# A change to a kernel

A Trainium2 kernel in raw Bass. Each change is traced through the code before it is run; then its result is given, and at the end why.

## The inputs

From the reference program:

~~~python
kernel_name = 'mk_flamingo_gated_d1_seqx_r8_f0e491'
~~~

The reference program's inputs, by name, type and shape:

~~~text
x: float32 [4, 256, 256]
ctx_512: float32 [4, 256, 64]
g_xattn: float32 [1]
g_ffn: float32 [1]
L0_xattn_q_norm_w: float32 [256]
L0_xattn_k_norm_w: float32 [64]
L0_xattn_w_out: float32 [256, 256]
L0_ffn_wq: float32 [256, 2048]
L0_ffn_bq: float32 [2048]
L0_ffn_wk: float32 [256, 2048]
L0_ffn_bk: float32 [2048]
L0_ffn_wv: float32 [256, 2048]
L0_ffn_bv: float32 [2048]
L0_ffn_wo: float32 [2048, 256]
L0_ffn_bo: float32 [256]
L0_ffn_ln1_w: float32 [256]
L0_ffn_ln1_b: float32 [256]
L0_ffn_ln2_w: float32 [256]
L0_ffn_ln2_b: float32 [256]
L0_ffn_w_gate: float32 [256, 4]
L0_ffn_we1: float32 [4, 256, 256]
L0_ffn_be1: float32 [4, 256]
L0_ffn_we2: float32 [4, 256, 256]
L0_ffn_be2: float32 [4, 256]
~~~

## The kernel

This version passes the check below. Parts that the changes do not touch are left out, as marked.

~~~python
from contextlib import ExitStack
import numpy as np
import concourse.bass as bass
from concourse import mybir
F32 = mybir.dt.float32
F32R = mybir.dt.float32r
BF16 = mybir.dt.bfloat16
I32 = mybir.dt.int32
ALU = mybir.AluOpType
ACT = mybir.ActivationFunctionType
AX = mybir.AxisListType
P = 128
B, S, D = 4, 256, 256
NT = B * S // P
KT = D // P
XH, XG, XD = 16, 4, 16
XS = 8
XP = 12
VP = 32
TLAG, VLAG = 3, 5
H, HD = 16, 128
NP = H // 2
U = 2 * B
NU = NP * U
LEAD = 6
E, I, IT = 4, 256, 2
NE = E * IT
WE_CUT = (KT * E * I + NE * D) // NP
BIG = 1e30
EPS = 1e-5
RSQRT_SEED = 1597463007.0
C_ID, C_MASK, C_XCOS, C_XSIN, C_RCOSQ, C_RSINQ, C_RCOSK, C_RSINK, C_TIE = 0, 128, 384, 416, 448, 704, 960, 1216, 1472
C_END = 1488
B_BQ, B_BK, B_L1W, B_L1B, B_L2W, B_L2B, B_BE1, B_END = 0, 16, 32, 34, 36, 38, 40, 48
R_QW, R_KW, R_BO, R_GX, R_GF, R_END = 0, 256, 320, 576, 577, 578
W_Q, W_K, W_V = 0, 1, 2
def build_kernel(nc, x, ctx_in, cst, cols, rows, bv, wqkv, wo, w_out_t, w_gate, be2, we, out):
    with ExitStack() as stack:
        def sb(name, shape, dt=F32):
            return stack.enter_context(nc.sbuf_tensor(name, shape, dt))
        def ps(name, shape=(P, 512), dt=F32):
            return stack.enter_context(nc.psum_tensor(name, list(shape), dt))
        def sem(name):
            return stack.enter_context(nc.semaphore(name))
# ... lines 45 to 50 left out
        bv_sb = sb("bv_sb", [P, H * HD])
# ... lines 52 to 74 left out
        QT = room[:, 0:4 * NT * P].rearrange("p (c n) -> p c n", c=4)
# ... lines 76 to 78 left out
        V = sb("V", [P, NT, 256])
# ... lines 80 to 83 left out
        PR = probs[:, 0:2, :]
# ... lines 85 to 95 left out
        G = sb("G", [P, 2, 512])
        GH = o_parts[:, :, :].rearrange("p m (k n) -> p m k n", k=IT)
        GL = qk_parts[:, :, :].rearrange("p m (k n) -> p m k n", k=IT)
# ... lines 99 to 101 left out
        kpack = V[:, :, :].rearrange("p t n -> p (t n)").bitcast(BF16).rearrange("p (n s d) -> p n s d", s=XS, d=XD)
        qpack = bv_sb[:, :].bitcast(BF16).rearrange("p (x t h s d) -> p x t h s d", x=2, t=2, h=8, s=XS)
        kT = yacc[:, :, :].rearrange("p t n -> p (t n)").bitcast(BF16).rearrange("p (b g n) -> p b g n", b=B, g=XG)
        qT = qk_room[:, :, :].rearrange("p a n -> p (a n)").bitcast(BF16).rearrange("p (x t h n) -> p x t h n", x=2, t=2, h=8)
        v_slots = room[:, 0:NT * XG * VP].rearrange("p (n d) -> p n d", d=VP)
        oT = V[:, 0:2, :]
        WC = sb("WC", [P, 2, 2, P])
        WS = sb("WS", [P, 2, 2, P])
        qf, qf2, qr = G[:, 0, 0:256], G[:, 0, 256:512], G[:, 1, 0:256]
        on = sb("on", [P, 2, D])
# ... lines 112 to 114 left out
        WKC = sb("WKC", [P, 2, 64])
        WKS = sb("WKS", [P, 2, 64])
# ... lines 117 to 121 left out
        bank = [ps(f"bank{n}") for n in range(8)]
        S_B = bank[0:2]
        PT_B = bank[2:4]
        O_B = bank[4:6]
        ident = cst_sb[:, C_ID:C_ID + P]
        ident_bf = bf_sb[:, 0:P]
        mask_bf = bf_sb[:, P:2 * P]
        names = """d_x0 d_x1 d_x2 d_x3 d_ctx d_cst d_rope d_cols d_rows d_bv d_wout d_small d_wqkv d_wo d_we d_sw0 d_sw1 d_out
        bf_ready dve_seq pool_seq ssk_done wtab_ready va_ready qn_ready q_parts qpack_ready kpack_ready
        m6_pe m7_pe m6_free m7_free s_pe s_max st_pe s_exp pv_pe oT_ready o_pe o_done tanh_done
        nh_ready yacc_init hT_ready hH_ready h_ready we_half we_ready
        wqk_ready wqk_half wqk_bias wv_ready wv_half wo_ready wo_half b_recip c_gmax c_gexp c_gdiff chunk_pe chunk_f chunk_cos chunk_sw rope_done split_high split_low
        b_s b_max b_exp b_norm b_pt b_ptcopy b_pv b_oH b_oL b_wo b_yadd v_pe v_ready
        c_nh c_tr c_hT c_hH c_h c_logit c_comb c_combT_pe c_combT c_be c_init c_mid c_gelu c_gH c_gL c_exp_pe c_acc c_fin"""
        s = {n: sem(n) for n in names.split()}
        def wait(eng, name, value):
            eng.wait_ge(s[name], value)
        x_v = x.rearrange("b (t p) d -> p (b t) d", p=P)
        ctx_v = ctx_in.rearrange("b (t p) d -> p (b t) d", p=P)
        out_v = out.rearrange("b (t p) d -> p (b t) d", p=P)
        def piece(k):
            g, j = divmod(k, 3)
            return (g, 0, [4 * g + n for n in range(4)]) if j == 0 else (g, 1, [4 * g + 2 * (j - 1) + n for n in range(2)])
        def block_of(z):
            return ((0, 0), (0, 1), (1, 1))[z]
        M6, M7 = [("Q", 0, 0, 0), ("Q", 0, 0, 1)], [("K", b) for b in range(B)]
        for b in range(B):
            M6 += [("Q", b, 1, 0), ("Q", b, 1, 1)] + ([("OT", b - 1)] if b else [])
            M6 += [("Q", b + 1, 0, 0), ("Q", b + 1, 0, 1)] if b + 1 < B else []
            M7 += [("PJ", b), ("NT", b)]
        M6 += [("OT", B - 1)]
        m6 = {e: n for n, e in enumerate(M6)}
        m7 = {e: n for n, e in enumerate(M7)}
        NPX = XP * B
        def steps(eng, step, peeled=1):
            for j in range(U):
                step(0, j)
            with eng.Fori(1, NP - peeled) as i:
                for j in range(U):
                    step(i, j)
            for i in range(NP - peeled, NP):
                for j in range(U):
                    step(i, j)
            for j in range(4):
                step(NP, j)
        def unit(i, j, lag):
            if not isinstance(i, int):
                return True
            return 0 <= U * i + j - lag < NU
        def chunk_at(j):
            return (j + LEAD) % 4, (j + LEAD) // 4 % 2
        def v_event(i, j):
            return j % 2 == 1 and (not isinstance(i, int) or (i < NP and 2 < B * i + (j + 3) // 2 < B * NP))
        def to_split(c, g):
            v = QT[:, c, 512 * g:512 * (g + 1)]
            if c % 2:
                return (v, *(k_split[:, m, c // 2, 512 * g:512 * (g + 1)] for m in range(2)))
            return (v.rearrange("p (b t n) -> p b t n", b=2, t=2)[:, :, 1, :], *(q_split[:, m, c // 2, 2 * g:2 * g + 2, :] for m in range(2)))
        def roped_low(eng, n, c, g):
            eng.wait_ge(s["split_high"], n + 1)
            v, high, low = to_split(c, g)
            eng.tensor_tensor(low, v, high.bitcast(F32), ALU.subtract).then_inc(s["split_low"], 1)
        h2T = qk_room[:, :, :].rearrange("p a n -> p (a n)").rearrange("p (k n) -> p k n", k=KT)
        second_nh = (nh, on)
        def output_bank(m):
            return bank[5 if isinstance(m, int) and m == NU // 2 - 1 else 7]
        def out_bank(m, hf):
            return bank[(6, 2)[m % 2] + hf]
        bank_bf = [bank[n][:, :].bitcast(BF16) for n in (6, 7)]
        block = stack.enter_context(nc.Block())
        @block.sync
        def _(sp):
            for b in range(B):
                sp.dma_start(x_sb[:, 2 * b:2 * b + 2, :], x_v[:, 2 * b:2 * b + 2, :]).then_inc(s[f"d_x{b}"], 16)
                if b == 0:
                    sp.dma_start(cst_sb[:, 0:C_RCOSQ], cst[:, 0:C_RCOSQ]).then_inc(s["d_cst"], 16)
            sp.dma_start(cols_sb[:, :], cols).then_inc(s["d_cols"], 16)
            sp.dma_start(cst_sb[:, C_RCOSQ:C_END], cst[:, C_RCOSQ:C_END]).then_inc(s["d_rope"], 16)
            sp.dma_start(stg[:, :, :, :], wqkv[0]).then_inc(s["d_wqkv"], 16)
            sp.dma_start(stgo[:, :, :], wo[0]).then_inc(s["d_wo"], 16)
            sp.dma_start(w_out_sb[:, :, :], w_out_t).then_inc(s["d_wout"], 16)
            sp.dma_start(stge[:, :], we[0]).then_inc(s["d_we"], 16)
            sp.dma_start(w_gate_sb[:, :, :], w_gate).then_inc(s["d_small"], 16)
            sp.dma_start(be2_sb[:, :], be2).then_inc(s["d_small"], 16)
            sp.wait_ge(s["wv_ready"], 1)
            sp.wait_ge(s["wqk_ready"], 4)
            sp.dma_start(stg[:, :, :, :], wqkv[1]).then_inc(s["d_wqkv"], 16)
            sp.wait_ge(s["wo_ready"], 1)
            sp.dma_start(stgo[:, :, :], wo[1]).then_inc(s["d_wo"], 16)
            sp.wait_ge(s["m6_pe"], m6["Q", B - 1, 1, 1] + 1)
            sp.dma_start(bv_sb[:, :], bv.to_broadcast([P, H * HD])).then_inc(s["d_bv"], 16)
            def swap(n, q):
                sp.wait_ge(s["chunk_f"], n + 1)
                sp.dma_start(qk_sw[0:64, q, :], qk_f[64:128, q, :]).then_inc(s[f"d_sw{q}"], 16)
                sp.dma_start(qk_sw[64:128, q, :], qk_f[0:64, q, :]).then_inc(s[f"d_sw{q}"], 16)
            for n in range(LEAD):
                swap(n, n % 2)
            def step(i, j):
                if unit(i, j, -LEAD):
                    swap(U * i + j + LEAD, j % 2)
            steps(sp, step)
            for b in range(B):
                sp.wait_ge(s["c_fin"], b + 1)
                sp.dma_start(out_v[:, 2 * b:2 * b + 2, :], yacc[:, 2 * b:2 * b + 2, :]).then_inc(s["d_out"], 16)
            sp.wait_ge(s["d_out"], 16 * B)
        @block.gpsimd
        def _(pool):
            seq = [0]
            def link(ins):
                seq[0] += 1
                ins.then_inc(s["pool_seq"], 1)
                pool.wait_ge(s["pool_seq"], seq[0])
            link(pool.memset(room[:, 0:NT * XG * VP], 0.0))
            pool.memset(v_slots[:, :, XD:XD + 1], 1.0).then_inc(s["va_ready"], 1)
            pool.wait_ge(s["d_rows"], 16)
            pool.wait_ge(s["d_cst"], 16)
            for t in range(2):
                def table(col, heads):
                    return cst_sb[:, col + t * XD:col + (t + 1) * XD].unsqueeze(1).to_broadcast([P, heads, XD])
# ... lines 241 to 254 left out
                    last = pool.tensor_tensor(ws[:, :, 8:16], w[:, :, 0:8], sn[:, :, 8:16], ALU.mult)
            link(last)
            def prep(b, X):
                if X == 0:
                    pool.wait_ge(s["qn_ready"], b + 1)
                if b:
                    pool.wait_ge(s["m6_pe"], m6["Q", b - 1, X, 1] + 1)
                qv = qn[:, :, X * P:(X + 1) * P]
                q4 = qv.rearrange("p t (h d) -> p t h d", d=XD)
                g4 = qf2[:, :].rearrange("p (t h d) -> p t h d", t=2, d=XD)
                w4 = WS[:, X, :, :].rearrange("p t (h d) -> p t h d", d=XD)
                pool.tensor_tensor(qf[:, :].rearrange("p (t n) -> p t n", t=2), qv, WC[:, X, :, :], ALU.mult)
                for t in range(2):
# ... lines 268 to 280 left out
            def low_qk(c, p):
                r, k = divmod(c, 2)
                col = B_BQ + 16 * k + 2 * p + r
                pool.tensor_copy(qk_bias[:, c:c + 1], cols_sb[:, bass.ds(col, 1)]).then_inc(s["wqk_bias"], 1)
                pool.wait_ge(s["wqk_half"], 4 * p + c + 1)
                pool.tensor_tensor(wqkL[:, c], stg[:, k, :, r * HD:(r + 1) * HD], wqkH[:, c].bitcast(F32),
                                   ALU.subtract).then_inc(s["wqk_ready"], 1)
            def low_v(p):
                pool.wait_ge(s["wv_half"], p + 1)
                pool.tensor_tensor(wvL[:, :, :], stg[:, W_V, :, :], wvH[:, :, :].bitcast(F32), ALU.subtract).then_inc(s["wv_ready"], 1)
            def low_o(p):
                pool.wait_ge(s["wo_half"], p + 1)
                pool.tensor_tensor(woL[:, :, :], stgo[:, :, :], woH[:, :, :].bitcast(F32), ALU.subtract).then_inc(s["wo_ready"], 1)
            prep(0, 0)
            prep(0, 1)
            pool.wait_ge(s["d_ctx"], 16)
            for b in range(B):
                if b == 0:
                    pool.wait_ge(s["va_ready"], 1)
                pool.tensor_copy(v_slots[:, 2 * XG * b:2 * XG * (b + 1), 0:XD], ctx_sb[:, 2 * b:2 * b + 2, :].rearrange("p t (g d) -> p (t g) d", d=XD)).then_inc(s["va_ready"], 1)
            prep(1, 0)
            prep(1, 1)
# ... lines 303 to 305 left out
            prep(3, 1)
            pool.wait_ge(s["d_wqkv"], 16)
            pool.wait_ge(s["d_cols"], 16)
            for c in range(4):
                r, k = divmod(c, 2)
# ... lines 311 to 313 left out
            low_v(0)
            pool.wait_ge(s["d_wo"], 16)
            pool.tensor_copy(woH[:, :, :], stgo[:, :, :]).then_inc(s["wo_half"], 1)
            low_o(0)
            def hidden_low(b):
                pool.wait_ge(s["hH_ready"], b + 1)
                cut = slice(256 * b, 256 * (b + 1))
                pool.tensor_tensor(hL[:, :, cut], hT[:, :, :], hH[:, :, cut].bitcast(F32), ALU.subtract).then_inc(s["h_ready"], 1)
                pool.wait_ge(s["nh_ready"], b + 1)
                y = yacc[:, 2 * b:2 * b + 2, :]
                pool.tensor_tensor(y, y, rows_sb[:, R_BO:R_BO + D].unsqueeze(1).to_broadcast([P, 2, D]), ALU.add).then_inc(s["yacc_init"], 1)
            def rope_sin(sw_count, q, k):
                pool.wait_ge(s[f"d_sw{q}"], sw_count)
                col = C_RSINK if k else C_RSINQ
                v = qk_sw[:, q, :].rearrange("p (b t) -> p b t", b=2)
                pool.tensor_tensor(v, v, cst_sb[:, col:col + 256].unsqueeze(1).to_broadcast([P, 2, 256]), ALU.mult).then_inc(s["chunk_sw"], 1)
            for b in range(B - 1):
                hidden_low(b)
            pool.wait_ge(s["d_rope"], 16)
            for n in range(LEAD):
                rope_sin(32 * (n // 2 + 1), n % 2, n % 2)
# ... lines 335 to 356 left out
            def hidden_low2(b):
                pool.wait_ge(s["c_hH"], b + 1)
                cut = slice(256 * b, 256 * (b + 1))
                pool.tensor_tensor(hL[:, :, cut], h2T[:, :, cut], hH[:, :, cut].bitcast(F32), ALU.subtract).then_inc(s["c_h"], 1)
            def middle_low(n):
                pool.wait_ge(s["c_gH"], n + 1)
                pool.tensor_tensor(GL[:, (n // 2) % 2, n % 2, :], G[:, n % 2, :], GH[:, (n // 2) % 2, n % 2, :].bitcast(F32),
                                   ALU.subtract).then_inc(s["c_gL"], 1)
# ... lines 365 to 371 left out
        def _(act):
            act.dma_start(ctx_sb[:, :, :], ctx_v).then_inc(s["d_ctx"], 16)
            act.dma_start(rows_sb[:, :], rows.to_broadcast([P, R_END])).then_inc(s["d_rows"], 16)
            act.wait_ge(s["d_ctx"], 16)
            for t in range(NT):
                ins = act.activation(kf2[:, t, :], ctx_sb[:, t, :], ACT.Square, accum_out=small[:, 8 + t:9 + t])
                ins.then_inc(s["ssk_done"], 1)
            act.wait_ge(s["d_rows"], 16)
            act.activation(small[:, 96:98], rows_sb[:, R_GX:R_GX + 2], ACT.Tanh).then_inc(s["tanh_done"], 1)
            def q_evac(b, X, t):
                n = m6["Q", b, X, t]
                act.wait_ge(s["m6_pe"], n + 1)
                if b:
                    act.wait_ge(s["st_pe"], XP * (b - 1) + 6 * (X + 1))
                act.activation(qT[:, X, t, :, :].rearrange("p h n -> p (h n)"), bank_bf[0][:, :], ACT.Copy).then_inc(s["m6_free"], 1)
            def o_evac(b):
                act.wait_ge(s["m6_pe"], m6["OT", b] + 1)
                act.activation(onT[:, :, :, :].rearrange("p k t n -> p (k t n)"), bank[6][:, :], ACT.Copy).then_inc(s["m6_free"], 1)
            def h_high(b):
                act.wait_ge(s["hT_ready"], b + 1)
                act.activation(hH[:, :, 256 * b:256 * (b + 1)], hT[:, :, :], ACT.Copy).then_inc(s["hH_ready"], 1)
            def oT_evac(m):
                act.wait_ge(s["pv_pe"], 3 * m + 3)
                if m >= 2:
                    act.wait_ge(s["o_pe"], m - 1)
                act.activation(oT[:, m % 2, :], bank[4][:, 0:256], ACT.Copy).then_inc(s["oT_ready"], 1)
            def x_exp(p):
                act.wait_ge(s["st_pe"], p + 1)
                if p >= 4:
                    act.wait_ge(s["pv_pe"], p - 3)
                act.activation(probs[:, p % 4, :], PT_B[p % 2][:, :], ACT.Exp).then_inc(s["s_exp"], 1)
            q_evac(0, 0, 0)
            q_evac(0, 0, 1)
            for p in range(NPX + VLAG):
                b, k = divmod(p, XP)
                if p < NPX:
                    if k in (3, 4):
                        q_evac(b, 1, k - 3)
                    if k == 8 and b:
                        o_evac(b - 1)
                    if k in (9, 10) and b + 1 < B:
                        q_evac(b + 1, 0, k - 9)
                if TLAG <= p < NPX + TLAG:
                    x_exp(p - TLAG)
                if k == 7 and b >= 2:
                    h_high(b - 2)
                if p >= 7 and p % 3 == 1:
                    oT_evac((p - 7) // 3)
            h_high(B - 2)
            o_evac(B - 1)
            def chunk_out(n, q, c, guard):
                act.wait_ge(s["chunk_pe"], n + 1)
                if guard:
                    act.wait_ge(s["rope_done"], n - 1)
                act.activation(qk_f[:, q, :], O_B[q][:, :], ACT.Identity, bias=qk_bias[:, c:c + 1]).then_inc(s["chunk_f"], 1)
            def roped_high(n, c, g):
                act.wait_ge(s["rope_done"], n + 1)
                v, high, _ = to_split(c, g)
                act.activation(high, v, ACT.Copy).then_inc(s["split_high"], 1)
            act.wait_ge(s["wqk_bias"], 4)
            for n in range(LEAD):
# ... lines 433 to 437 left out
            def step(i, j):
                T = U * i + j
# ... lines 440 to 456 left out
                if unit(i, j, 1):
                    act.wait_ge(s["b_pt"], T)
                    if unit(i, j, 3):
                        act.wait_ge(s["b_pv"], T - 2)
                    act.activation(PTs[:, 1 - q, 0:384], bank[2][:, 0:384], ACT.Copy).then_inc(s["b_ptcopy"], 1)
                if unit(i, j, 2):
                    act.wait_ge(s["b_pv"], T - 1)
                    if unit(i, j, 6):
                        act.wait_ge(s["b_wo"], 4 * i + (j - 2) // 2 - 1)
                    act.activation(oH[:, ((j - 2) // 2) % 2, q, :], bank[3][:, 0:256], ACT.Copy).then_inc(s["b_oH"], 1)
                if unit(i, j, -LEAD):
                    roped_high(U * i + j + 4, j % 4, (j + 4) // 4 % 2)
                if more and j < 4:
                    if j == 0:
                        act.wait_ge(s["d_wqkv"], 16 * (i + 2))
                    r, k = divmod(j, 2)
                    act.activation(wqkH[:, j], stg[:, k, :, r * HD:(r + 1) * HD], ACT.Copy).then_inc(s["wqk_half"], 1)
                if j == 3 and not (isinstance(i, int) and (i == 0 or i >= NP)):
                    act.wait_ge(s["d_wo"], 16 * (i + 1))
                    act.wait_ge(s["b_wo"], 4 * i)
                    act.activation(woH[:, :, :], stgo[:, :, :], ACT.Copy).then_inc(s["wo_half"], 1)
                if more and j == 4:
                    act.wait_ge(s["v_pe"], 4 * i + 4)
# ... lines 480 to 494 left out
            def hidden_high2(b):
                act.wait_ge(s["c_hT"], b + 1)
                act.activation(hH[:, :, 256 * b:256 * (b + 1)], h2T[:, :, 256 * b:256 * (b + 1)], ACT.Copy).then_inc(s["c_hH"], 1)
# ... lines 498 to 519 left out
        def _(dve):
            seq = [0]
            def link(ins):
                seq[0] += 1
                ins.then_inc(s["dve_seq"], 1)
                dve.wait_ge(s["dve_seq"], seq[0])
            def rsqrt_seed(v, y, h):
                dve.tensor_scalar(y.bitcast(I32), v.bitcast(I32), -0.5, RSQRT_SEED, ALU.mult, ALU.add)
                link(dve.tensor_scalar(h, v, -0.5, None, ALU.mult))
            def rsqrt_step(h, y, t, n):
                if n <= 2:
                    for c in range(n):
                        ins = dve.tensor_scalar(t[:, c:c + 1], y[:, c:c + 1], y[:, c:c + 1], h[:, c:c + 1], ALU.mult, ALU.mult)
                    link(ins)
                else:
                    link(dve.tensor_tensor(t, y, y, ALU.mult))
                    link(dve.tensor_tensor(t, t, h, ALU.mult))
                link(dve.scalar_tensor_tensor(y, t, 1.5, y, ALU.add, ALU.mult))
            dve.wait_ge(s["d_cst"], 16)
            dve.tensor_copy(ident_bf, ident)
            dve.tensor_scalar(mask_bf, cst_sb[:, C_MASK + P:C_MASK + 2 * P], -1.0, None, ALU.mult).then_inc(s["bf_ready"], 1)
            SM = lambda a, n: small[:, a:a + n]
            q_scale = lambda n: 32 + n if n < 2 else 54 + n
            def stats(first, last):
                for t in range(first, last):
                    if t % 2 == 0:
                        dve.wait_ge(s[f"d_x{t // 2}"], 16)
                    ins = dve.bn_stats(bnst[:, t, :], x_sb[:, t, :])
                link(ins)
                for t in range(first, last):
                    ins = dve.bn_aggr(mv[:, t, :], bnst[:, t, :])
                link(ins)
# ... lines 552 to 558 left out
            def norm_q(b):
                if b:
                    dve.wait_ge(s["q_parts"], 2 * b)
                for t in range(2):
                    n = 2 * b + t
                    ins = dve.tensor_scalar(qn[:, t, :], x_sb[:, n, :], mv[:, n, 0:1], small[:, q_scale(n):q_scale(n) + 1], ALU.subtract, ALU.mult)
                ins.then_inc(s["qn_ready"], 1)
# ... lines 566 to 584 left out
            dve.tensor_copy(kpack[:, :, 3:6, :], kpack[:, :, 0:3, :])
            dve.tensor_copy(kpack[:, :, 6:8, :], kpack[:, :, 0:2, :]).then_inc(s["kpack_ready"], 1)
            def pack(b, X):
                dve.wait_ge(s["q_parts"], 2 * b + X + 1)
                v = qpack[:, X, :, :, :, :].rearrange("p t h s d -> p (t h) s d")
                dve.tensor_copy(v[:, :, 1, :], v[:, :, 0, :])
                dve.tensor_copy(v[:, :, 2, :], v[:, :, 0, :])
                dve.tensor_copy(v[:, :, 4, :], v[:, :, 3, :])
                dve.tensor_copy(v[:, :, 5, :], v[:, :, 3, :])
                dve.tensor_copy(v[:, :, 7, :], v[:, :, 6, :]).then_inc(s["qpack_ready"], 1)
            def k_out(b):
                dve.wait_ge(s["m7_pe"], m7["K", b] + 1)
                dve.tensor_copy(kT[:, b, :, :].rearrange("p g n -> p (g n)"), bank_bf[1][:, :]).then_inc(s["m7_free"], 1)
            k_out(0)
            pack(0, 0)
            stats(2, NT)
            k_out(1)
            link(dve.tensor_scalar(SM(48, 6), mv[:, 2:NT, 1], 1.0 + EPS, EPS * EPS, ALU.mult, ALU.add))
            rsqrt_seed(SM(48, 6), SM(56, 6), SM(124, 6))
            rsqrt_step(SM(124, 6), SM(56, 6), SM(130, 6), 6)
            k_out(2)
            rsqrt_step(SM(124, 6), SM(56, 6), SM(130, 6), 6)
            k_out(3)
            def norm_out(m):
                b, g = divmod(m, XG)
                dve.wait_ge(s["o_pe"], m + 1)
                if g == 0 and b:
                    dve.wait_ge(s["m6_pe"], m6["OT", b - 1] + 1)
                o = bank[5][:, 0:256].rearrange("p (t h d) -> p t h d", t=2, h=4)
                r = rden[:, m % 2, :, :]
                dve.reciprocal(r.unsqueeze(3), o[:, :, :, XD:XD + 1]).then_inc(s["o_done"], 1)
                dve.wait_ge(s["o_done"], 2 * m + 1)
                ins = dve.tensor_tensor(on[:, :, 64 * g:64 * (g + 1)].rearrange("p t (h d) -> p t h d", d=XD), o[:, :, :, 0:XD],
                                        r.unsqueeze(3).to_broadcast([P, 2, 4, XD]), ALU.mult)
                ins.then_inc(s["o_done"], 1)
            def residual(b, phase):
                v, y, h, w = SM(112, 4), SM(116, 4), SM(120, 4), SM(136, 4)
                xb = x_sb[:, 2 * b:2 * b + 2, :]
                if phase == 0:
                    dve.wait_ge(s["m7_pe"], m7["PJ", b] + 1)
                    dve.wait_ge(s["tanh_done"], 1)
                    ins = dve.scalar_tensor_tensor(xb.rearrange("p t n -> p (t n)"), bank[7][:, :], small[:, 96:97],
                                                   xb.rearrange("p t n -> p (t n)"), ALU.mult, ALU.add)
                    ins.then_inc(s["m7_free"], 1)
                if phase == 1:
                    dve.wait_ge(s["m7_free"], m7["PJ", b] + 1)
                    for t in range(2):
                        ins = dve.bn_stats(bnst[:, t, :], x_sb[:, 2 * b + t, :])
# ... lines 633 to 642 left out
                if phase == 5:
# ... lines 644 to 646 left out
                    if b:
                        dve.wait_ge(s["m7_pe"], m7["NT", b - 1] + 1)
                    for t in range(2):
                        n = 2 * b + t
                        ins = dve.tensor_scalar(nh[:, t, :], x_sb[:, n, :], mv[:, n, 0:1], y[:, 2 + t:3 + t], ALU.subtract, ALU.mult)
                    ins.then_inc(s["nh_ready"], 1)
            def affine(b, dst, bank_n, w, bias):
                for k in range(KT):
                    ins = dve.tensor_scalar(dst[:, k, :], bank[bank_n][:, 256 * k:256 * (k + 1)], cols_sb[:, w + k:w + k + 1],
                                            cols_sb[:, bias + k:bias + k + 1], ALU.mult, ALU.add)
                return ins
            def hidden_t(b):
                dve.wait_ge(s["m7_pe"], m7["NT", b] + 1)
                if b == 0:
                    dve.wait_ge(s["d_cols"], 16)
                else:
                    dve.wait_ge(s["h_ready"], b)
                ins = affine(b, hT, 7, B_L1W, B_L1B)
                ins.then_inc(s["m7_free"], 1)
                dve.wait_ge(s["m7_free"], m7["NT", b] + 1)
                dve.memset(small[:, 110:111], 0.0).then_inc(s["hT_ready"], 1)
            def x_max(p):
                b, k = divmod(p, XP)
                g, t, heads = piece(k)
                m, z = divmod(p, 3)
                a = (0, 4, 6)[z]
                dve.wait_ge(s["s_pe"], p + 1)
                if z == 0 and m >= 3:
                    dve.wait_ge(s["st_pe"], 3 * (m - 2))
                dve.tensor_reduce(nxm[:, m % 3, a:a + len(heads)], S_B[p % 2][:, :].rearrange("p (h n) -> p h n", h=len(heads)),
                                  AX.X, ALU.max, negate=True).then_inc(s["s_max"], 1)
# ... lines 678 to 700 left out
            def rope_cos(n, q, c, cols_):
                dve.wait_ge(s["chunk_f"], n + 1)
                col = C_RCOSK if c % 2 else C_RCOSQ
                dve.tensor_tensor(QT[:, c, cols_].rearrange("p (b t) -> p b t", b=2), qk_f[:, q, :].rearrange("p (b t) -> p b t", b=2),
                                  cst_sb[:, col:col + 256].unsqueeze(1).to_broadcast([P, 2, 256]), ALU.mult).then_inc(s["chunk_cos"], 1)
            def rope_add(n, q, c, cols_):
                dve.wait_ge(s["chunk_sw"], n + 1)
                dve.wait_ge(s["chunk_cos"], n + 1)
                dve.tensor_tensor(QT[:, c, cols_], QT[:, c, cols_], qk_sw[:, q, :], ALU.add).then_inc(s["rope_done"], 1)
            def v_out(m, b, p):
                dve.wait_ge(s["v_pe"], m + 1)
                bias = bv_sb[:, bass.ds(256 * p, 256)].unsqueeze(1).to_broadcast([P, 2, 256])
                dve.tensor_tensor(V[:, 2 * b:2 * b + 2, :], bank[6][:, :].rearrange("p (t n) -> p t n", t=2), bias, ALU.add).then_inc(s["v_ready"], 1)
# ... lines 714 to 759 left out
            def second_t(b):
                dve.wait_ge(s["c_tr"], b + 1)
                affine(b, h2T[:, :, 256 * b:256 * (b + 1)], 4, B_L2W, B_L2B).then_inc(s["c_hT"], 1)
            def o_low(T, j):
                dve.wait_ge(s["b_oH"], T - 1)
                h = oH[:, ((j - 2) // 2) % 2, j % 2, :]
                dve.tensor_tensor(oL[:, ((j - 2) // 2) % 2, j % 2, :], bank[3][:, 0:256], h.bitcast(F32), ALU.subtract).then_inc(s["b_oL"], 1)
            def maxima(i, j):
                T, q = U * i + j, j % 2
                dve.wait_ge(s["b_s"], T + 1)
                if unit(i, j, 2):
                    dve.wait_ge(s["b_exp"], 2 * (T - 1))
                dve.memset(small[:, 111:112], 0.0)
                dve.tensor_tensor_reduce(sm[:, q, 0:P], S_B[q][:, 0:P], cst_sb[:, C_MASK + P:C_MASK + 256], 1.0, 3e38,
                                         ALU.add, ALU.min, nm[:, q, 0:1])
                dve.tensor_tensor_reduce(sm[:, q, P:3 * P], S_B[q][:, P:3 * P], cst_sb[:, C_MASK:C_MASK + 256], 1.0, 3e38,
                                         ALU.add, ALU.min, nm[:, q, 1:2]).then_inc(s["b_max"], 1)
# ... lines 777 to 785 left out
            def step(i, j):
                T = U * i + j
# ... lines 788 to 888 left out
                        xb = x_sb[:, 2 * b:2 * b + 2, :].rearrange("p t n -> p (t n)")
                        dve.scalar_tensor_tensor(y, y, small[:, 97:98], xb, ALU.mult, ALU.add).then_inc(s["c_fin"], 1)
        @block.tensor
        def _(pe):
            pe.wait_ge(s["bf_ready"], 1)
            pe.wait_ge(s["d_cst"], 16)
            pe.wait_ge(s["kpack_ready"], 1)
            def k_turn(b):
                if b:
                    pe.wait_ge(s["m7_free"], b)
                for g in range(XG):
                    for t in range(2):
                        ins = pe.transpose(bank_bf[1][:, (2 * g + t) * P:(2 * g + t + 1) * P],
                                           kpack[:, (2 * b + t) * XG + g, :, :].rearrange("p s d -> p (s d)"), ident_bf)
                ins.then_inc(s["m7_pe"], 1)
            def q_turn(b, X, t):
                n = m6["Q", b, X, t]
                pe.wait_ge(s["qpack_ready"], 2 * b + X + 1)
                if n:
                    pe.wait_ge(s["m6_free"], n)
                for h in range(8):
                    ins = pe.transpose(bank_bf[0][:, h * P:(h + 1) * P], qpack[:, X, t, h, :, :].rearrange("p s d -> p (s d)"), ident_bf)
                ins.then_inc(s["m6_pe"], 1)
            def out_turn(b):
                n = m6["OT", b]
                pe.wait_ge(s["o_done"], 2 * XG * (b + 1))
                pe.wait_ge(s["m6_free"], n)
                for k in range(KT):
                    for t in range(2):
                        ins = pe.transpose(bank[6][:, (2 * k + t) * P:(2 * k + t + 1) * P], on[:, t, k * P:(k + 1) * P], ident)
                ins.then_inc(s["m6_pe"], 1)
            def out_project(b):
                n = m7["PJ", b]
                pe.wait_ge(s["m6_free"], m6["OT", b] + 1)
                pe.wait_ge(s["m7_free"], n)
                if b == 0:
                    pe.wait_ge(s["d_wout"], 16)
                for t in range(2):
                    for k in range(KT):
                        ins = pe.matmul(bank[7][:, 256 * t:256 * (t + 1)], onT[:, k, t, :], w_out_sb[:, k, :], start=(k == 0), stop=(k == 1))
                ins.then_inc(s["m7_pe"], 1)
            def norm_turn(b):
                n = m7["NT", b]
                pe.wait_ge(s["nh_ready"], b + 1)
                pe.wait_ge(s["m7_free"], n)
                for k in range(KT):
                    for t in range(2):
                        ins = pe.transpose(bank[7][:, (2 * k + t) * P:(2 * k + t + 1) * P], nh[:, t, k * P:(k + 1) * P], ident)
                ins.then_inc(s["m7_pe"], 1)
            def x_scores(p):
                b, k = divmod(p, XP)
                g, t, heads = piece(k)
                width = P * (t + 1)
                pe.wait_ge(s["m6_free"], m6["Q", b, k // 6, 1] + 1)
                if k == 0:
                    pe.wait_ge(s["m7_free"], b + 1)
                if p >= 2:
                    pe.wait_ge(s["s_max"], p - 1)
                for n, h in enumerate(heads):
                    pe.matmul(S_B[p % 2][:, n * width:(n + 1) * width], qT[:, h // 8, t, h % 8, :], kT[:, b, g, 0:width], start=True, stop=False)
                    ins = pe.matmul(S_B[p % 2][:, (n + 1) * width - P:(n + 1) * width], ident_bf, mask_bf, start=False, stop=True)
                ins.then_inc(s["s_pe"], 1)
            def x_turned(p):
                b, k = divmod(p, XP)
                m, z = divmod(p, 3)
                g, h = k // 3, 4 * (k // 3)
                kt, t = block_of(z)
                pe.wait_ge(s["s_max"], 3 * m + (1 if z == 0 else 3))
                if p >= 2:
                    pe.wait_ge(s["s_exp"], p - 1)
                by_head = PT_B[p % 2][:, :].rearrange("p (h n) -> p h n", h=4)
                pe.matmul(by_head, kT[:, b, g, kt * P:(kt + 1) * P], qT[:, h // 8, t, h % 8:h % 8 + 4, :], start=True, stop=False)
                if kt == t:
                    pe.matmul(by_head, mask_bf, ident_bf.unsqueeze(1).to_broadcast([P, 4, P]), start=False, stop=False)
                for n in range(4):
                    ins = pe.matmul(PT_B[p % 2][:, n * P:(n + 1) * P], nxm[:, m % 3, 4 * t + n:4 * t + n + 1].to_broadcast([P, P]), ident_bf,
                                    start=False, stop=(n == 3))
                ins.then_inc(s["st_pe"], 1)
            def x_values(p):
                b, k = divmod(p, XP)
# ... lines 969 to 979 left out
            def o_turn(m):
                pe.wait_ge(s["oT_ready"], m + 1)
                if m:
                    pe.wait_ge(s["o_done"], 2 * m)
                for t in range(2):
                    ins = pe.transpose(bank[5][:, t * P:(t + 1) * P], oT[:, m % 2, t * P:(t + 1) * P], ident)
                ins.then_inc(s["o_pe"], 1)
            k_turn(0)
            q_turn(0, 0, 0)
            k_turn(1)
            q_turn(0, 0, 1)
            k_turn(2)
            k_turn(3)
            for p in range(NPX + VLAG):
                b, k = divmod(p, XP)
                if p < NPX:
                    x_scores(p)
                    if k in (3, 4):
                        q_turn(b, 1, k - 3)
                    if k == 8 and b:
                        out_turn(b - 1)
                    if k == 9 and b:
                        out_project(b - 1)
                    if k in (9, 10) and b + 1 < B:
                        q_turn(b + 1, 0, k - 9)
                if TLAG <= p < NPX + TLAG:
                    x_turned(p - TLAG)
                if k == 5 and b >= 2:
                    norm_turn(b - 2)
                if p >= 9 and p % 3 == 0:
                    o_turn((p - 9) // 3)
# ... lines 1011 to 1013 left out
            def three(outp, pairs):
                n = 3 * len(pairs)
                m = 0
                for (aH, aL), (bH, bL) in pairs:
                    for l, r in ((aH, bL), (aL, bH), (aH, bH)):
                        ins = pe.matmul(outp, l, r, start=(m == 0), stop=(m == n - 1))
                        m += 1
                return ins
            def project_qk(n, q, c, g, guard):
                if guard:
                    pe.wait_ge(s["chunk_f"], n - 1)
                cut = slice(512 * g, 512 * (g + 1))
                three(O_B[q][:, :], [((wqkH[:, c, k, :], wqkL[:, c, k, :]), (hH[:, k, cut], hL[:, k, cut])) for k in range(KT)]).then_inc(s["chunk_pe"], 1)
            def project_v(m, b, guard):
                if guard:
                    pe.wait_ge(s["v_ready"], m)
                for t in range(2):
                    cut = slice((2 * b + t) * P, (2 * b + t + 1) * P)
                    ins = three(bank[6][:, 256 * t:256 * (t + 1)], [((hH[:, k, cut], hL[:, k, cut]), (wvH[:, k, :], wvL[:, k, :])) for k in range(KT)])
                ins.then_inc(s["v_pe"], 1)
# ... lines 1034 to 1036 left out
            project_qk(0, 0, 0, 0, False)
            o_turn(NPX // 3 - 1)
            out_turn(B - 1)
            project_qk(1, 1, 1, 0, False)
            out_project(B - 1)
            pe.wait_ge(s["wv_ready"], 1)
            pe.wait_ge(s["m6_free"], len(M6))
            project_v(0, 0, False)
            project_qk(2, 0, 2, 0, True)
            project_v(1, 1, True)
            project_qk(3, 1, 3, 0, True)
            norm_turn(B - 1)
            def scores(i, j):
                T = U * i + j
                b, r = j // 2, j % 2
                pe.wait_ge(s["split_low"], U * i + 4 * (j // 4) + 2 * r + 2)
                if unit(i, j, 2):
                    pe.wait_ge(s["b_max"], T - 1)
                first = slice(256 * b, 256 * b + P)
                pe.matmul(S_B[j % 2][:, 0:P], QT[:, 2 * r, first], QT[:, 2 * r + 1, first], start=True, stop=True)
                three(S_B[j % 2][:, P:3 * P], [([q_split[:, m, r, b, :] for m in range(2)],
                                                [k_split[:, m, r, 256 * b:256 * (b + 1)] for m in range(2)])]).then_inc(s["b_s"], 1)
            pe.wait_ge(s["h_ready"], 3)
            project_v(2, 2, True)
            pe.wait_ge(s["m7_free"], len(M7))
            pe.wait_ge(s["h_ready"], B)
            project_qk(4, 0, 0, 1, True)
            scores(0, 0)
            project_qk(5, 1, 1, 1, True)
            def step(i, j):
                T = U * i + j
# ... lines 1068 to 1108 left out
            def second_turn(b):
                pe.wait_ge(s["c_nh"], b + 1)
                if b:
                    pe.wait_ge(s["c_hT"], b)
                for k in range(KT):
                    for t in range(2):
                        ins = pe.transpose(bank[4][:, (2 * k + t) * P:(2 * k + t + 1) * P], second_nh[b % 2][:, t, k * P:(k + 1) * P], ident)
                ins.then_inc(s["c_tr"], 1)
            def step_and_turns(i, j):
                step(i, j)
                if isinstance(i, int) and i == NP and j in (1, 3):
                    second_turn(j // 2)
            steps(pe, step_and_turns)
            def middle_part(n, first, size):
                c, m = divmod(n, NE)
                cut = slice(512 * c + first, 512 * c + first + size)
                return three(bank[n % 2][:, first:first + size],
                             [((we1H[:, k, m * P:(m + 1) * P], we1L[:, k, m * P:(m + 1) * P]), (hH[:, k, cut], hL[:, k, cut])) for k in range(KT)])
            def middle(n):
                if n >= 2:
                    pe.wait_ge(s["c_gelu"], n - 1)
                if n == NE:
                    pe.wait_ge(s["c_h"], B)
                middle_part(n, 0, 512).then_inc(s["c_mid"], 1)
# ... lines 1133 to 1189 left out
    def angles(width):
        inv = f(1.0) / f(10000.0) ** (np.arange(0, width, 2, dtype=f) / f(width))
        a = np.arange(S, dtype=f)[:, None] * inv[None, :].astype(f)
        return np.cos(a).astype(f), np.sin(a).astype(f)
# ... lines 1194 to 1206 left out
def kernel(**inputs):
# ... lines 1208 to 1211 left out
    def kxn(m, n):
        return m.reshape(n, P, *m.shape[1:]).swapaxes(0, 1)
    def col(v):
        return v.reshape(-1, P).T
    def pairs(m):
        return m.reshape(KT, P, NP, 256).transpose(2, 1, 0, 3)
# ... lines 1218 to 1236 left out
    for name, v in arrays.items():
        args.append(nc.dram_tensor(name, v.shape, mybir.dt.from_np(v.dtype), kind="ExternalInput").ap())
    args.append(nc.dram_tensor("out_y", (B, S, D), F32, kind="ExternalOutput").ap())
# ... lines 1240 to 1243 left out
~~~

## The check

Each version is built for the chip and then run in the instruction-level simulator with its race detector on. The run must end, and the outputs must be finite and agree with the reference within bounds. A version can fail by a data race, a semaphore race, a deadlock, NaN or inf, wrong values, a read of memory that it has not written, or a refusal by the build. The simulator fills memory that was never written with NaN and refuses most reads of bytes that still belong to an earlier tile.

## Change 1, to the kernel above

~~~diff
--- before.py
+++ after.py
@@ -126,7 +126,7 @@
         ident = cst_sb[:, C_ID:C_ID + P]
         ident_bf = bf_sb[:, 0:P]
         mask_bf = bf_sb[:, P:2 * P]
-        names = """d_x0 d_x1 d_x2 d_x3 d_ctx d_cst d_rope d_cols d_rows d_bv d_wout d_small d_wqkv d_wo d_we d_sw0 d_sw1 d_out
+        names = """d_x0 d_x1 d_x2 d_x3 d_ctx d_cst d_rope d_cols d_rows d_bv d_wout d_small d_wqkv d_wo d_we d_sw0 d_sw1 d_kT d_qT d_out
         bf_ready dve_seq pool_seq ssk_done wtab_ready va_ready qn_ready q_parts qpack_ready kpack_ready
         m6_pe m7_pe m6_free m7_free s_pe s_max st_pe s_exp pv_pe oT_ready o_pe o_done tanh_done
         nh_ready yacc_init hT_ready hH_ready h_ready we_half we_ready
@@ -144,14 +144,12 @@
             return (g, 0, [4 * g + n for n in range(4)]) if j == 0 else (g, 1, [4 * g + 2 * (j - 1) + n for n in range(2)])
         def block_of(z):
             return ((0, 0), (0, 1), (1, 1))[z]
-        M6, M7 = [("Q", 0, 0, 0), ("Q", 0, 0, 1)], [("K", b) for b in range(B)]
+        M7 = [(e, b) for b in range(B) for e in ("PJ", "NT")]
+        m7 = {e: n for n, e in enumerate(M7)}
+        TURNS = [(0, 0)]
         for b in range(B):
-            M6 += [("Q", b, 1, 0), ("Q", b, 1, 1)] + ([("OT", b - 1)] if b else [])
-            M6 += [("Q", b + 1, 0, 0), ("Q", b + 1, 0, 1)] if b + 1 < B else []
-            M7 += [("PJ", b), ("NT", b)]
-        M6 += [("OT", B - 1)]
-        m6 = {e: n for n, e in enumerate(M6)}
-        m7 = {e: n for n, e in enumerate(M7)}
+            TURNS += [(b, 1)] + ([(b + 1, 0)] if b + 1 < B else [])
+        q_turned = {e: 32 * (n + 1) for n, e in enumerate(TURNS)}
         NPX = XP * B
         def steps(eng, step, peeled=1):
             for j in range(U):
@@ -187,7 +185,6 @@
             return bank[5 if isinstance(m, int) and m == NU // 2 - 1 else 7]
         def out_bank(m, hf):
             return bank[(6, 2)[m % 2] + hf]
-        bank_bf = [bank[n][:, :].bitcast(BF16) for n in (6, 7)]
         block = stack.enter_context(nc.Block())
         @block.sync
         def _(sp):
@@ -203,12 +200,26 @@
             sp.dma_start(stge[:, :], we[0]).then_inc(s["d_we"], 16)
             sp.dma_start(w_gate_sb[:, :, :], w_gate).then_inc(s["d_small"], 16)
             sp.dma_start(be2_sb[:, :], be2).then_inc(s["d_small"], 16)
+            def k_turn(b):
+                for t in range(2):
+                    n = XG * (2 * b + t)
+                    sp.dma_start_transpose(kT[:, b, :, t * P:(t + 1) * P], kpack[:, n:n + XG, :, :].rearrange("p g s d -> p (g s d)")).then_inc(s["d_kT"], 16)
+            sp.wait_ge(s["kpack_ready"], 1)
+            k_turn(0)
+            for n, (b, X) in enumerate(TURNS):
+                sp.wait_ge(s["qpack_ready"], 2 * b + X + 1)
+                if b:
+                    sp.wait_ge(s["st_pe"], XP * (b - 1) + 6 * (X + 1))
+                for t in range(2):
+                    sp.dma_start_transpose(qT[:, X, t, :, :], qpack[:, X, t, :, :, :].rearrange("p h s d -> p (h s d)")).then_inc(s["d_qT"], 16)
+                if n == 0:
+                    for later in range(1, B):
+                        k_turn(later)
             sp.wait_ge(s["wv_ready"], 1)
             sp.wait_ge(s["wqk_ready"], 4)
             sp.dma_start(stg[:, :, :, :], wqkv[1]).then_inc(s["d_wqkv"], 16)
             sp.wait_ge(s["wo_ready"], 1)
             sp.dma_start(stgo[:, :, :], wo[1]).then_inc(s["d_wo"], 16)
-            sp.wait_ge(s["m6_pe"], m6["Q", B - 1, 1, 1] + 1)
             sp.dma_start(bv_sb[:, :], bv.to_broadcast([P, H * HD])).then_inc(s["d_bv"], 16)
             def swap(n, q):
                 sp.wait_ge(s["chunk_f"], n + 1)
@@ -258,7 +269,7 @@
                 if X == 0:
                     pool.wait_ge(s["qn_ready"], b + 1)
                 if b:
-                    pool.wait_ge(s["m6_pe"], m6["Q", b - 1, X, 1] + 1)
+                    pool.wait_ge(s["d_qT"], q_turned[b - 1, X])
                 qv = qn[:, :, X * P:(X + 1) * P]
                 q4 = qv.rearrange("p t (h d) -> p t h d", d=XD)
                 g4 = qf2[:, :].rearrange("p (t h d) -> p t h d", t=2, d=XD)
@@ -378,14 +389,8 @@
                 ins.then_inc(s["ssk_done"], 1)
             act.wait_ge(s["d_rows"], 16)
             act.activation(small[:, 96:98], rows_sb[:, R_GX:R_GX + 2], ACT.Tanh).then_inc(s["tanh_done"], 1)
-            def q_evac(b, X, t):
-                n = m6["Q", b, X, t]
-                act.wait_ge(s["m6_pe"], n + 1)
-                if b:
-                    act.wait_ge(s["st_pe"], XP * (b - 1) + 6 * (X + 1))
-                act.activation(qT[:, X, t, :, :].rearrange("p h n -> p (h n)"), bank_bf[0][:, :], ACT.Copy).then_inc(s["m6_free"], 1)
             def o_evac(b):
-                act.wait_ge(s["m6_pe"], m6["OT", b] + 1)
+                act.wait_ge(s["m6_pe"], b + 1)
                 act.activation(onT[:, :, :, :].rearrange("p k t n -> p (k t n)"), bank[6][:, :], ACT.Copy).then_inc(s["m6_free"], 1)
             def h_high(b):
                 act.wait_ge(s["hT_ready"], b + 1)
@@ -400,17 +405,11 @@
                 if p >= 4:
                     act.wait_ge(s["pv_pe"], p - 3)
                 act.activation(probs[:, p % 4, :], PT_B[p % 2][:, :], ACT.Exp).then_inc(s["s_exp"], 1)
-            q_evac(0, 0, 0)
-            q_evac(0, 0, 1)
             for p in range(NPX + VLAG):
                 b, k = divmod(p, XP)
                 if p < NPX:
-                    if k in (3, 4):
-                        q_evac(b, 1, k - 3)
                     if k == 8 and b:
                         o_evac(b - 1)
-                    if k in (9, 10) and b + 1 < B:
-                        q_evac(b + 1, 0, k - 9)
                 if TLAG <= p < NPX + TLAG:
                     x_exp(p - TLAG)
                 if k == 7 and b >= 2:
@@ -592,24 +591,17 @@
                 dve.tensor_copy(v[:, :, 4, :], v[:, :, 3, :])
                 dve.tensor_copy(v[:, :, 5, :], v[:, :, 3, :])
                 dve.tensor_copy(v[:, :, 7, :], v[:, :, 6, :]).then_inc(s["qpack_ready"], 1)
-            def k_out(b):
-                dve.wait_ge(s["m7_pe"], m7["K", b] + 1)
-                dve.tensor_copy(kT[:, b, :, :].rearrange("p g n -> p (g n)"), bank_bf[1][:, :]).then_inc(s["m7_free"], 1)
-            k_out(0)
             pack(0, 0)
             stats(2, NT)
-            k_out(1)
             link(dve.tensor_scalar(SM(48, 6), mv[:, 2:NT, 1], 1.0 + EPS, EPS * EPS, ALU.mult, ALU.add))
             rsqrt_seed(SM(48, 6), SM(56, 6), SM(124, 6))
             rsqrt_step(SM(124, 6), SM(56, 6), SM(130, 6), 6)
-            k_out(2)
             rsqrt_step(SM(124, 6), SM(56, 6), SM(130, 6), 6)
-            k_out(3)
             def norm_out(m):
                 b, g = divmod(m, XG)
                 dve.wait_ge(s["o_pe"], m + 1)
                 if g == 0 and b:
-                    dve.wait_ge(s["m6_pe"], m6["OT", b - 1] + 1)
+                    dve.wait_ge(s["m6_pe"], b)
                 o = bank[5][:, 0:256].rearrange("p (t h d) -> p t h d", t=2, h=4)
                 r = rden[:, m % 2, :, :]
                 dve.reciprocal(r.unsqueeze(3), o[:, :, :, XD:XD + 1]).then_inc(s["o_done"], 1)
@@ -892,36 +884,20 @@
         def _(pe):
             pe.wait_ge(s["bf_ready"], 1)
             pe.wait_ge(s["d_cst"], 16)
-            pe.wait_ge(s["kpack_ready"], 1)
-            def k_turn(b):
+            def out_turn(b):
+                pe.wait_ge(s["o_done"], 2 * XG * (b + 1))
                 if b:
-                    pe.wait_ge(s["m7_free"], b)
-                for g in range(XG):
-                    for t in range(2):
-                        ins = pe.transpose(bank_bf[1][:, (2 * g + t) * P:(2 * g + t + 1) * P],
-                                           kpack[:, (2 * b + t) * XG + g, :, :].rearrange("p s d -> p (s d)"), ident_bf)
-                ins.then_inc(s["m7_pe"], 1)
-            def q_turn(b, X, t):
-                n = m6["Q", b, X, t]
-                pe.wait_ge(s["qpack_ready"], 2 * b + X + 1)
-                if n:
-                    pe.wait_ge(s["m6_free"], n)
-                for h in range(8):
-                    ins = pe.transpose(bank_bf[0][:, h * P:(h + 1) * P], qpack[:, X, t, h, :, :].rearrange("p s d -> p (s d)"), ident_bf)
-                ins.then_inc(s["m6_pe"], 1)
-            def out_turn(b):
-                n = m6["OT", b]
-                pe.wait_ge(s["o_done"], 2 * XG * (b + 1))
-                pe.wait_ge(s["m6_free"], n)
+                    pe.wait_ge(s["m6_free"], b)
                 for k in range(KT):
                     for t in range(2):
                         ins = pe.transpose(bank[6][:, (2 * k + t) * P:(2 * k + t + 1) * P], on[:, t, k * P:(k + 1) * P], ident)
                 ins.then_inc(s["m6_pe"], 1)
             def out_project(b):
                 n = m7["PJ", b]
-                pe.wait_ge(s["m6_free"], m6["OT", b] + 1)
-                pe.wait_ge(s["m7_free"], n)
-                if b == 0:
+                pe.wait_ge(s["m6_free"], b + 1)
+                if b:
+                    pe.wait_ge(s["m7_free"], n)
+                else:
                     pe.wait_ge(s["d_wout"], 16)
                 for t in range(2):
                     for k in range(KT):
@@ -939,9 +915,10 @@
                 b, k = divmod(p, XP)
                 g, t, heads = piece(k)
                 width = P * (t + 1)
-                pe.wait_ge(s["m6_free"], m6["Q", b, k // 6, 1] + 1)
+                if k % 6 == 0:
+                    pe.wait_ge(s["d_qT"], q_turned[b, k // 6])
                 if k == 0:
-                    pe.wait_ge(s["m7_free"], b + 1)
+                    pe.wait_ge(s["d_kT"], 32 * (b + 1))
                 if p >= 2:
                     pe.wait_ge(s["s_max"], p - 1)
                 for n, h in enumerate(heads):
@@ -984,24 +961,14 @@
                 for t in range(2):
                     ins = pe.transpose(bank[5][:, t * P:(t + 1) * P], oT[:, m % 2, t * P:(t + 1) * P], ident)
                 ins.then_inc(s["o_pe"], 1)
-            k_turn(0)
-            q_turn(0, 0, 0)
-            k_turn(1)
-            q_turn(0, 0, 1)
-            k_turn(2)
-            k_turn(3)
             for p in range(NPX + VLAG):
                 b, k = divmod(p, XP)
                 if p < NPX:
                     x_scores(p)
-                    if k in (3, 4):
-                        q_turn(b, 1, k - 3)
                     if k == 8 and b:
                         out_turn(b - 1)
                     if k == 9 and b:
                         out_project(b - 1)
-                    if k in (9, 10) and b + 1 < B:
-                        q_turn(b + 1, 0, k - 9)
                 if TLAG <= p < NPX + TLAG:
                     x_turned(p - TLAG)
                 if k == 5 and b >= 2:
@@ -1040,7 +1007,7 @@
             project_qk(1, 1, 1, 0, False)
             out_project(B - 1)
             pe.wait_ge(s["wv_ready"], 1)
-            pe.wait_ge(s["m6_free"], len(M6))
+            pe.wait_ge(s["m6_free"], B)
             project_v(0, 0, False)
             project_qk(2, 0, 2, 0, True)
             project_v(1, 1, True)
~~~

### Trace

1. The diff, in order.
 - Names: `d_kT` and `d_qT` are added.
 - Tables: `M6` goes. `M7` keeps only PJ and NT. `TURNS` and `q_turned` are new.
 - `bank_bf` goes.
 - SP: `k_turn` and a loop of `dma_start_transpose` fill `kT` (bytes of `yacc`) and `qT` (bytes of `qk_room`) from `kpack` (bytes of `V`) and `qpack` (bytes of `bv_sb`). The `m6_pe` wait before the `bv_sb` load goes.
 - Pool: `prep` waits on `d_qT`.
 - ACT: `q_evac` goes, and `o_evac` waits `b + 1`.
 - DVE: `k_out` goes, and `norm_out` waits `m6_pe >= b`.
 - PE: `k_turn` and `q_turn` go. `out_turn`, `out_project`, `x_scores` and the wait before `project_v` get new numbers.

2. Tables. TURNS = (0,0),(0,1),(1,0),(1,1),(2,0),(2,1),(3,0),(3,1). `q_turned` = 32, 64, ..., 256. Each turn issues two DMAs of +16, so the totals agree. For K, four batches of two DMAs give 128, and the waits are 32, 64, 96, 128. M7 = PJ0, NT0, PJ1, NT1, ..., with indices 0 to 7.

3. Shapes. `kpack` has 8192 bytes per partition, 4096 bf16 = 32 groups of 128. Slot index (2b+t)*4+g matches `n = XG * (2 * b + t)`. The source is [128, 512] and the destination [128, 4, 128] with a group pitch of 256. For Q the source is [128, 1024] and the destination [128, 8, 128]. The dtype is 2 bytes, the destination is SBUF and the issuing engine is SP; the Trainium skill's DMA page asks for exactly these, along with a partition count that is a multiple of 16 and 32-byte alignment. Offsets of t*256 bytes satisfy that. How the builder maps groups into a 3-D destination is not printed; the block-wise reading gives the old layout.

4. Two transpose streams at once? Every printed transposing DMA is on SP, so there is one stream. The corruption hazard between streams does not arise.

5. Do the counts on bank 6 and bank 7 hold? `m6_pe` now rises only in `out_turn`: 1, 2, 3, 4. `o_evac(b)` waits b+1 and `norm_out` at batch b waits b, meaning OT b-1 is done. `out_turn(b)` waits `m6_free >= b`. `project_v(0)` waits `m6_free >= 4`, all four evacuations. On bank 7, PJ0 waits nothing because it is the first writer; NT0 waits `m7_free >= 1`; PJ1 waits 2; the final wait is 8. These all match.

6. Could SP block for ever? Turn (0,0) needs `qpack_ready >= 1`, from `pack(0,0)`, which waits only for Pool. Turn (1,0) needs `qpack_ready >= 3`; `prep(1,0)` needs `d_qT >= 32`, already issued. It also needs `st_pe >= 6`, reachable with turn (0,0) and K batch 0. Turn (3,1) needs `st_pe >= 36`, the end of batch 2. The weight, `w_out` and x loads are issued before all of this. `stg` reload comes later than the turns, but its consumers are in the pair loop. No cycle appears in the printed lines.

7. Is WAR on `qT` covered? Turn (b,X) waits `st_pe >= 12(b-1)+6(X+1)`, the same value as before, and PE matmuls finish in order, so the score reads before it are done as well. That is sound.

8. Does a wait on `d_kT` name one set of increments? SP issues `k_turn(0)`, then turn (0,0), then without any wait on `d_kT`:
 `for later in range(1, B): k_turn(later)`
 So up to eight DMAs of +16 can be in flight on one semaphore. PE waits `pe.wait_ge(s["d_kT"], 32 * (b + 1))`, first with 32. Between issue of K batch 0 and batch 1 the only gate is `qpack_ready >= 1`, raised by DVE after Pool work, which says nothing about either transpose having landed. The DMA page states that completion is not FIFO per issuing engine, that each engine posts its own increment, and that two DMAs in flight on one semaphore can satisfy a wait before the earlier has fully landed. Thus 32 can be reached with part of batch 0 missing and part of batch 1 counted.
 The existing code uses `d_x0` to `d_x3` for staged waits on x, while `d_out` is awaited only at its full total. `d_sw0` and `d_sw1` are awaited at 32 per pair, with the next pair gated by `chunk_f`. The new counter has no such gate. By its count alone, this is a wait that different increments can meet.

9. Does `d_qT` behave the same way? Turn (0,0) makes 32; turn (0,1) waits `qpack_ready >= 2`. `prep(0,1)` has b = 0 and no wait on `d_qT`. PE at k = 0 waits 32 and `prep(1,0)` waits 32. For turn (1,0), `prep(1,0)` waited only for 32, so it may overlap (0,1) unless `st_pe >= 6` orders it; that in turn needs only the 32. The same defect is likely on this second semaphore.

10. What replaced the removed wait before `sp.dma_start(bv_sb[:, :], ...)`? SP now has `wv_ready >= 1`, `wqk_ready >= 4` and `wo_ready >= 1`. Pool raises these after `prep(3,1)`, whose own wait is `q_turned[2,1]` = 192. Nothing on that path waits for 224 or 256, the turns (3,0) and (3,1). The last transposes read `qpack`, which is `bv_sb`. The page says nothing orders DMAs across the 16 engines, so the load can overwrite bytes still being read: a possible data race, later in the run than steps 8 and 9.

11. `oT` shares `V` bytes 0 to 2047, which is `kpack` batch 0. `oT_evac(0)` follows `pv_pe >= 3`, hence follows scores that waited on `d_kT >= 32`. This would hold if that wait were exact, so it leans on step 8. `v_out` into `V` comes after the wait for 128, which is a complete total.

12. Weighing. Geometry, legality and bank counts hold, and no cycle was found. The first suspect access is PE's first `d_kT >= 32`, with batches 1 to 3 issued behind batch 0 and no SP wait for batch 0 between them. The `bv_sb` overwrite comes much later. Forecast: the detector should object to the shared DMA counters as a semaphore race. A pass would require same-queue DMA completions to be treated as ordered. A data race report on `bv_sb` is the runner-up.

Verdict before the run: it fails with a semaphore race (chance of passing: 17 in 100).

### Result

The version failed with a data race.

~~~text
RaceCondition: Single-core race (core 0)
WRITE(bv_sb) without proper synchronization with prior op READ(bv_sb) that updates d_qT to 240, but this WRITE only waited on d_qT >= 224. Both are SDMA packets (numbered per (queue, engine) ring, over the whole run, in the order their producers registered them): prior is packets on HWDGE queue of SP (qSPDynamicHW) engines 0,1,2,3,4,5,6,7,8,9,10,11,12,13,14,15 (#35 on engine 0); current is packets on HWDGE queue of SP (qSPDynamicHW) engines 0,1,2,3,4,5,6,7,8,9,10,11,12,13,14,15 (#39 on engine 0): the two DMAs spray these bytes over their engines differently (or the simulator does not know whic [cut]
Prior Instruction I-102 :  SP DmaTransposeAnt wait:S[st_pe]>=36 out=[dt.bfloat16@qk_room_set+2048:[[4096, 128], [128, 8], [1, 128]]] in=[dt.bfloat16@bv_sb_set+2048:[[4096, 128], [1, 1024]]] tile_src_rows=16 tile_src_cols=128  update:S[d_qT]+=16
Current Instruction I-109 :  SP DMACopy out=[dt.float32@bv_sb_set:[[2048, 128], [1, 2048]]] in=[dt.float32@in_bv_set:[[0, 128], [1, 2048]]] queue=qSPDynamicHW mode=Copy oob_is_err=True cce_op=AluOpType.bypass single_packet=False ant_dge_precooked=True  update:S[d_bv]+=16
~~~

## Trying a fix

Step 10 found this fault: the last `qpack` transpose, I-102, takes `d_qT` to 240 on its way to 256, while the `bv_sb` load I-109 is ordered only after 224. The load must wait for 256. SP waits on `d_kT` and `d_qT` are added for the batches of steps 8 and 9 too.

~~~diff
--- before.py
+++ after.py
@@ -214,5 +214,7 @@
                     sp.dma_start_transpose(qT[:, X, t, :, :], qpack[:, X, t, :, :, :].rearrange("p h s d -> p (h s d)")).then_inc(s["d_qT"], 16)
                 if n == 0:
+                    sp.wait_ge(s["d_qT"], 32)
                     for later in range(1, B):
+                        sp.wait_ge(s["d_kT"], 32 * later)
                         k_turn(later)
             sp.wait_ge(s["wv_ready"], 1)
@@ -221,4 +223,5 @@
             sp.wait_ge(s["wo_ready"], 1)
             sp.dma_start(stgo[:, :, :], wo[1]).then_inc(s["d_wo"], 16)
+            sp.wait_ge(s["d_qT"], q_turned[B - 1, 1])
             sp.dma_start(bv_sb[:, :], bv.to_broadcast([P, H * HD])).then_inc(s["d_bv"], 16)
             def swap(n, q):
~~~

At 256 all sixteen Q transposes have landed, so no read of `bv_sb` remains when the load starts. The waits for 32, 64 and 96 keep each K batch behind the previous one, and turn (0,1) behind turn (0,0); later turns are ordered through `st_pe`. Every awaited DMA is already issued, so no cycle arises. What remains is a wrong block layout from the transposes, or a race that the first error hid. A pass is likelier than not. Chance of passing: 79 in 100.

The patched version passed the check.

One sentence before the patch is wrong: I-102 is the first of the two transposes of turn (3,1), which takes `d_qT` to 240, and the last `qpack` transpose is the one after it, which takes it to 256. The run confirms that the wait for 256 removes the reported race and that the added SP waits do not deadlock; the patched version was not run on a chip. The patch cures the fault. It gives up the overlap of the K batches with one another, and of turn (0,0) with K batch 1. The need for the waits on 32, 64 and 96 is not proven.

## Why change 1 failed

The deciding rule is in the Trainium skill's DMA page: nothing orders DMAs across the 16 engines, and issue on one queue is no substitute for the completion semaphore. Before the change, `sp.wait_ge(s["m6_pe"], m6["Q", B - 1, 1, 1] + 1)` held the load behind PE's last read of `qpack`. A chip is exposed as well, with corrupted batch 3 queries possible (not run).

The trace in hindsight. Step 10 reached the pair, but step 12 ranked it as runner-up because it comes "much later", and assumed that the checker objects first to shared DMA counters. The first run named `bv_sb` instead.

Step 10 is right that Pool's path needs only 192, but it missed SP's own earlier wait, `st_pe` >= 36, and so counted turn (3,0) as exposed. `x_scores(36)`, which waits for 224, precedes `x_turned(35)`, so only turn (3,1) is exposed.

The same PE order corrects step 6: `st_pe` >= 6 needs turn (0,1), since `x_scores(6)` waits 64 first. There is still no cycle, as SP issued that turn earlier. Step 9's "needs only the 32" is false too: each turn from (0,1) on follows the previous one's full count, leaving no turns overlapping.

The DMA page warns that a wait on shared counts such as those of step 8 can pass before the earlier DMA has landed. The patched version orders the K batches by waits of their own.

To carry over. When transposing DMAs replace engine reads of a buffer that is later overwritten, check that the overwrite is ordered after the full completion count of all those DMAs, by its own wait or through another engine's, in place of the removed engine wait. To find what is already ordered, follow the program order of the engine that raises each awaited semaphore.
